# A change to a kernel

A Trainium2 kernel in raw Bass. Each change is traced through the code before it is run; then its result is given, and at the end why.

## The kernel

This version passes the check below. Parts that the changes do not touch are left out, as marked.

~~~python
from contextlib import ExitStack
import numpy as np
import concourse.bass as bass
from concourse import mybir
F32 = mybir.dt.float32
F32R = mybir.dt.float32r
U32 = mybir.dt.uint32
ALU = mybir.AluOpType
ACT = mybir.ActivationFunctionType
AX_X = mybir.AxisListType.X
P = 128
B, NQ, D = 32, 32, 512
S = 257
SE = 258
T = B * NQ
NT = T // P
SEQ = P // NQ
DC = D // P
HALF = 512
NHALF = T // HALF
DH = 64
HH = 8
E0, I0, K0 = 16, 256, 4
# ... lines 24 to 30 stand in the diff
MASKED = -3.4028234663852886e38
LN_EPS = 1e-5
F_SIZE, R_SIZE = 74 * 256, 69 * 256
N_SIZE = 2304
class Links:
    def __init__(self, engine, sem):
        self.engine, self.sem, self.done, self.turn, self.k, self.per = engine, sem, 0, 0, 0, 0
    def enter(self, turn, per):
        self.turn, self.per, self.k = turn * per, per, 0
    def leave(self, turns):
        assert self.k == self.per, (self.k, self.per)
        self.done, self.turn, self.k, self.per = self.done + turns * self.per, 0, 0, 0
    def link(self, instruction):
        instruction.then_inc(self.sem, 1)
        self.k += 1
        self.engine.wait_ge(self.sem, self.turn + (self.done + self.k))
# ... lines 47 to 51 left out
    def take(self, *shape):
        n = int(np.prod(shape))
        at, self.at = self.at, self.at + n + n % 2
        assert self.at <= self.size, ("arena", self.at, self.size)
        ap = self.tensor[:, at:at + n]
        if len(shape) > 1:
            names = "abcd"[:len(shape)]
            ap = ap.rearrange(f"p ({' '.join(names)}) -> p {' '.join(names)}", **dict(zip(names, shape)))
        return ap
def build(nc, d, out):
    with ExitStack() as ctx:
# ... lines 63 to 65 left out
        def sem(name):
            layer_sems.append(nc.alloc_semaphore(name=name))
            return layer_sems[-1]
# ... lines 69 to 83 left out
        ident = sb("ident", [P, P])
# ... lines 85 to 91 left out
        banks = ctx.enter_context(nc.psum_tensor("banks", [P, 8, 512], F32))
        ones, earlier = sb("ones", [P, P], F32R), sb("earlier", [P, P], F32R)
        normed_dram = nc.dram_tensor("normed_scratch", [T, D], F32, kind="Internal").ap()
        vlast_dram = nc.dram_tensor("vlast_scratch", [B, DC, D], F32, kind="Internal").ap()
        def mm3(psum, lh, ll, rh, rl, first=True, last=True):
            pe.matmul(psum, lh, rh, start=first, stop=False)
            pe.matmul(psum, lh, rl, start=False, stop=False)
            return pe.matmul(psum, ll, rh, start=False, stop=last)
        def chunks(ap):
            return ap.rearrange("p (c t) -> p c t", c=DC)
        s_x, s_id = sem("x_loaded"), sem("ident_made")
        with nc.Block() as block:
# ... lines 104 to 108 left out
            def _(eng):
                pool.memset(ident[:], 0.0).then_inc(s_id, 1)
# ... lines 111 to 120 left out
        def row_statistics(eng, sem_added, count, passed, n):
            eng.wait_ge(sem_added, count)
            eng.sem_inc(passed, 1)
            dve.bn_stats(stats[:, n, :], x[:, n, :])
        def layer_norm(tag, affine=None, ahead=None, rows=None):
            f = Area(na, N_SIZE)
            L = 2 if affine else 4
# ... lines 128 to 131 left out
            s_gain, s_stats, s_mom, s_root = (sem(f"{tag}_{n}") for n in ("gain", "statistics", "moments", "root"))
            s_xn, s_turned, s_hi, s_lo, s_links = (sem(f"{tag}_{n}") for n in ("normed", "turned", "high", "low", "links"))
            s_rows = [sem(f"{tag}_rows_stored{u}") for u in range(L)] if rows is not None else None
            with nc.Block() as block:
                @block.sync
                def _(eng):
# ... lines 138 to 140 left out
                    if rows is not None:
                        for u in range(L):
                            eng.sem_inc(s_rows[u], 16)
                        with eng.Fori(0, NT // L) as i:
                            for u in range(L):
                                eng.wait_ge(s_xn, L * i + u + 1)
                                eng.dma_start(rows.rearrange("(t p) d -> t p d", p=P)[L * i + u],
                                              xn[u]).then_inc(s_rows[u], 16)
                        for u in range(L):
                            eng.wait_ge(s_rows[u], 16 + 16 * (NT // L))
# ... lines 151 to 162 left out
                def _(eng):
# ... lines 164 to 179 left out
                    def normalise(n, u, k):
                        eng.wait_ge(s_turned, n + 1)
                        if rows is not None:
                            eng.wait_ge(s_rows[u], 16 * k + 16)
# ... lines 184 to 190 left out
                    def low_part(n, u):
                        eng.wait_ge(s_hi, n + 1)
                        dve.tensor_tensor(xl[:, :, bass.ts(n, P)], chunks(banks[:, u, :]),
                                          xh[:, :, bass.ts(n, P)].bitcast(F32), ALU.subtract).then_inc(s_lo, 1)
                    eng.sem_inc(s_lo, L)
# ... lines 196 to 208 left out
                def _(eng):
# ... lines 210 to 214 left out
                    def high_part(n, u):
                        eng.wait_ge(s_turned, n + 1 + L)
                        act.activation(xh[:, :, bass.ts(n, P)], chunks(banks[:, u, :]), ACT.Copy).then_inc(s_hi, 1)
# ... lines 218 to 229 left out
                def _(eng):
                    eng.sem_inc(s_turned, L)
                    with pe.Fori(0, NT // L) as i:
                        for u in range(L):
# ... lines 234 to 239 left out
                            ins.then_inc(s_turned, 1)
        def split_programs(tag, weights, staging):
            s_ld = [sem(f"{tag}_weight{k}") for k in range(len(weights))]
            s_hi = [sem(f"{tag}_high{k}") for k in range(len(weights))]
            s_w = [sem(f"{tag}_split{k}") for k in range(len(weights))]
# ... lines 245 to 250 left out
            def high(eng, which=range(len(weights))):
                for k in which:
                    eng.wait_ge(s_ld[k], 16)
                    act.activation(weights[k][0], staging[k % slots], ACT.Copy).then_inc(s_hi[k], 1)
            def low(eng, which=range(len(weights))):
                for k in which:
                    hi, lo, _ = weights[k]
                    eng.wait_ge(s_hi[k], 1)
                    pool.tensor_tensor(lo, staging[k % slots], hi.bitcast(F32), ALU.subtract).then_inc(s_w[k], 1)
            return load, high, low, s_w
        def columns(w):
            return w.rearrange("(c p) n -> p c n", p=P)
        def cross_one_head():
# ... lines 264 to 278 left out
            s_ctxT = [sem(f"xa_ctxT{j}") for j in range(SEQ)]
            s_sc, s_bk = sem("xa_scores"), sem("xa_bk_split")
# ... lines 281 to 286 left out
            s_b, s_mm, s_hi, s_out = sem("xa_biases"), sem("xa_product"), sem("xa_high"), sem("xa_taken")
# ... lines 288 to 290 left out
            with nc.Block() as block:
# ... lines 292 to 313 left out
                def _(eng):
# ... lines 315 to 318 left out
                    dve.tensor_tensor(bk_parts[:, :, 1], bk, bk_parts[:, :, 0].bitcast(F32),
                                      ALU.subtract).then_inc(s_bk, 1)
# ... lines 321 to 336 left out
                def _(eng):
                    for j, (h, kind, c) in enumerate(jobs):
# ... lines 339 to 341 left out
                        cols = slice(c * P, (c + 1) * P)
# ... lines 343 to 371 left out
            own, last = f.take(SEQ), [f.take(SEQ) for _ in range(2)]
# ... lines 373 to 375 left out
            s_ctx = [sem(f"xa_ctx{j}") for j in range(SEQ)]
            s_passed, s_cl, s_own, s_last = (sem(f"xa_{n}") for n in ("passed", "last_rows", "own", "p_last"))
            (s_qg, s_bias, s_exp, s_tp, s_pt, s_pv, s_a, s_at, s_ah, s_al, s_o, s_x, s_links) = (
                sem(f"xa_{n}") for n in ("q_tile", "bias", "exp", "p_turned", "p_kept", "pv", "a_kept",
                                         "a_turned", "a_high", "a_low", "out", "x_added", "links"))
            with nc.Block() as block:
                @block.sync
                def _(eng):
                    def load_rows(n):
                        eng.wait_ge(s_pv, SEQ * n + SEQ)
                        eng.dma_start(cl[0:SEQ, :], d["ctxLast"][bass.ds(SEQ * n, SEQ), :]).then_inc(s_cl, 16)
# ... lines 387 to 395 left out
                def _(eng):
                    pool.memset(own, 1.0).then_inc(s_own, 1)
# ... lines 398 to 404 left out
                def _(eng):
                    def q_tile(n, u):
                        eng.wait_ge(s_sc, SEQ * n + SEQ)
                        act.activation(qg[u], qp[:, :, bass.ts(n, P)], ACT.Copy).then_inc(s_qg, 1)
# ... lines 409 to 412 left out
                    def a_high(n, u):
                        eng.wait_ge(s_at, n + 1)
                        act.activation(at[u][0], chunks(banks[:, 6, :]), ACT.Copy).then_inc(s_ah, 1)
                    eng.sem_inc(s_exp, LEAD)
# ... lines 417 to 428 left out
                def _(eng):
                    links = Links(eng, s_links)
                    eng.sem_inc(s_pt, LEAD)
                    eng.sem_inc(s_a, LEAD)
                    eng.sem_inc(s_al, 1)
                    eng.sem_inc(s_x, 1)
# ... lines 435 to 441 left out
                    def last_p(n, u):
                        eng.wait_ge(s_exp, n + 1 + LEAD)
                        dve.tensor_scalar(last[u], own, pr[u][:, S - 1:S], None, ALU.mult).then_inc(s_last, 1)
# ... lines 445 to 449 left out
                    def a_low(n, u):
                        eng.wait_ge(s_ah, n + 1)
                        dve.tensor_tensor(at[u][1], chunks(banks[:, 6, :]), at[u][0].bitcast(F32),
                                          ALU.subtract).then_inc(s_al, 1)
# ... lines 454 to 488 left out
                def _(eng):
                    eng.sem_inc(s_sc, 2 * SEQ)
                    eng.sem_inc(s_pv, SEQ)
# ... lines 492 to 500 left out
                    def turn_p(n, u):
# ... lines 502 to 505 left out
                        pe.transpose(banks[0:SEQ, 2 + u, 2 * P:3 * P], last[u], ident[:]).then_inc(s_tp, 1)
                    def p_ctx(n, u):
                        eng.wait_ge(s_pt, n + 1 + LEAD)
# ... lines 509 to 518 left out
                    def turn_a(n, u):
                        eng.wait_ge(s_a, n + 1 + LEAD)
# ... lines 521 to 549 left out
        def self_attention(tag, low_rank):
# ... lines 551 to 563 left out
            s_c = sem(f"{tag}_constants")
            s_cl = sem(f"{tag}_constant_loads")
            pb = zero_off
            first_half = half_weights(tag, low_rank, 0, HD, EC, f1, r1, rqk, rv)
            if low_rank:
# ... lines 569 to 573 left out
                s_mm, s_hi, s_lo = sem(f"{tag}0_product"), sem(f"{tag}0_high"), sem(f"{tag}0_low")
# ... lines 575 to 599 left out
            if low_rank:
              with nc.Block() as block:
# ... lines 602 to 610 left out
                def _(eng):
                    for j, (h, k) in enumerate(jobs):
                        eng.wait_ge(s_mm, j + 1)
                        act.activation((rqk, rv)[k][0][:, h * HALF:(h + 1) * HALF], banks[:, j, :],
                                       ACT.Copy).then_inc(s_hi, 1)
# ... lines 616 to 637 left out
        def half_weights(tag, low_rank, hh, HD, EC, f1, r1, rqk, rv):
# ... lines 639 to 654 left out
            else:
# ... lines 656 to 658 left out
                def part(k):
# ... lines 660 to 669 left out
        def half_of_heads(tag, low_rank, hh, scale, HD, EC, bo, pb, mask, ss, bqc, bkc, bvb, rqk, rv, buffers, programs,
# ... lines 671 to 676 left out
            s_mm, s_out = sem(f"{name}_qk_product"), sem(f"{name}_qk_taken")
            jobs = [(k, e, h) for k in range(2) for e in range(EC) for h in range(NHALF)]
            NB = 4
            with nc.Block() as block:
# ... lines 681 to 714 left out
                def _(eng):
                    for j, (k, e, h) in enumerate(jobs):
                        if j >= NB:
                            eng.wait_ge(s_out, j - NB + 1)
                        cols, tok = slice(e * P, (e + 1) * P), slice(h * HALF, (h + 1) * HALF)
# ... lines 720 to 736 left out
            (s_g, s_v, s_vg, s_s, s_sh, s_ex, s_pb, s_o, s_oh, s_ol, s_y, s_xa, s_links) = (
                sem(f"{name}_{n}") for n in ("tile", "v", "v_kept", "scores", "shifted", "exp", "p_turned", "o",
                                             "o_high", "o_low", "out", "x_added", "links"))
            s_passed, s_qk, s_vk, s_xb = (sem(f"{name}_{n}") for n in ("passed", "qk_tile", "v_unbiased", "x_biased"))
# ... lines 741 to 751 left out
            def there(n):
                return not isinstance(n, int) or n < NT
            with nc.Block() as block:
# ... lines 755 to 787 left out
                def _(eng):
                    def qk_tile(n, u):
                        eng.wait_ge(s_s, n + 1)
                        act.activation(qg[u], qt[:, :, bass.ts(n, P)], ACT.Copy)
                        act.activation(kg[u], kt[:, :, bass.ts(n, P)], ACT.Copy).then_inc(s_qk, 1)
# ... lines 793 to 795 left out
                    def keep_v(n, u):
                        eng.wait_ge(s_v, n + 1 + LEAD)
                        eng.wait_ge(s_o, n + 1)
                        act.activation(vg[u], chunks(banks[:, 4 * u, :]), ACT.Copy).then_inc(s_vk, 1)
                    def o_high(n, u):
                        eng.wait_ge(s_o, n + 1 + LEAD)
                        act.activation(ot[u][0], chunks(banks[:, 4 * u + 3, :]), ACT.Copy).then_inc(s_oh, 1)
# ... lines 803 to 820 left out
                def _(eng):
                    links = Links(eng, s_links)
                    eng.sem_inc(s_xa, LEAD)
                    def shifted(n, u):
                        bs = banks[:, 4 * u + 1:4 * u + 3, :].rearrange("p k (h t) -> p (k h) t", h=4)
                        eng.wait_ge(s_s, n + 1 + LEAD)
                        eng.sem_inc(s_passed, 1)
# ... lines 828 to 835 left out
                        dve.tensor_tensor(sh[u], ss[u], mx[:, u, :].unsqueeze(2).to_broadcast([P, HH, NQ]),
                                          ALU.subtract).then_inc(s_sh, 1)
                    def o_low(n, u):
                        eng.wait_ge(s_oh, n + 1)
                        dve.tensor_tensor(ot[u][1], chunks(banks[:, 4 * u + 3, :]), ot[u][0].bitcast(F32),
                                          ALU.subtract).then_inc(s_ol, 1)
                    def turned(n, u):
# ... lines 843 to 851 left out
                    def add(n, u):
                        eng.wait_ge(s_y, n + 1)
# ... lines 854 to 872 left out
                def _(eng):
                    eng.sem_inc(s_s, LEAD)
                    eng.sem_inc(s_v, LEAD)
                    eng.sem_inc(s_o, LEAD)
# ... lines 877 to 893 left out
                    def p_v(n, u):
                        eng.wait_ge(s_vg, n + 1)
                        eng.wait_ge(s_pb, n + 1)
                        for h in range(HH):
                            rows = slice(DH * (h % 2), DH * (h % 2) + DH)
# ... lines 899 to 903 left out
                    def output(n, u):
                        eng.wait_ge(s_ol, n + 1)
                        for c in range(EC):
                            ins = mm3(banks[:, 4 * u, :], ot[u][0][:, c, :], ot[u][1][:, c, :], wo[0][:, c, :],
                                      wo[1][:, c, :], c == 0, c == EC - 1)
                        ins.then_inc(s_y, 1)
                    def step(n, u):
                        p_v(n, u)
                        if there(n + 2):
                            scores(n + 2, u)
                        if there(n + 1):
                            values(n + 1, 1 - u)
                        output(n, u)
                    scores(0, 0)
                    scores(1, 1)
                    values(0, 0)
                    all_steps(pe, step)
        class Plan:
            def __init__(self, layer):
                self.layer, self.experts, self.choices = layer, (E0, E1)[layer], (K0, K1)[layer]
                self.routed = (self.choices * T + self.experts * (CAP - 1)) // CAP
                self.shared = layer == 0
                self.kinds = self.choices + self.shared
                self.tiles = self.routed + (T // CAP if self.shared else 0)
                self.units = (I0, I1)[layer] // P
# ... lines 929 to 940 stand in the diff
            lg, sc, sel, t1 = (f.take(NT, E) for _ in range(4))
            r = Area(ra, R_SIZE)
            gate_high, gate_low, kept = r.take(DC, P), r.take(DC, P), r.take(NT, E)
            gt, eq = f.take(NT, E, E), f.take(NT, E, E)
            tri = f.take(E, E)
            gm, gk = f.take(NT, G0), f.take(NT, G0)
            mx, sm, rank = f.take(NT), f.take(NT), f.take(NT, E)
            before, end, first_slot = f.take(E), f.take(E), f.take(NT, E)
            need = [f.take(E) for _ in range(T // CAP)]
            choice_slot, choice_weight = f.take(plan.kinds, NT, E), f.take(plan.kinds, NT, E)
            slot, group, place, bits = (f.take(plan.kinds, NT) for _ in range(4))
            from_zero, ids = f.take(P), f.take(NT)
            in_block, in_place = r.take(KN, H), r.take(KN, P)
            tile_end, tile_expert = f.take(plan.tiles, E), f.take(plan.tiles)
            s_ld, s_tri, s_clear, s_gate, s_mm, s_act, s_in, s_kept, s_spread, s_links = (
                sem(f"{tag}_{n}") for n in ("gate", "earlier", "cleared", "gate_split", "products", "activated", "shifted",
                                            "kept", "spread", "links"))
            def compare(links, v, n, dst):
# ... lines 959 to 962 left out
                own = v.unsqueeze(3).to_broadcast([P, NT, n, n])
                dve.tensor_tensor(a4, other, own, ALU.is_gt)
                links.link(dve.tensor_tensor(b4, other, own, ALU.is_equal))
# ... lines 966 to 975 left out
            def gate_highs(eng, which):
                if which:
                    eng.wait_ge(s_ld, 32 if layer == 0 else 16)
                    act.activation(gate_high, gate, ACT.Copy).then_inc(s_gate, 1)
            def gate_lows(eng, _):
# ... lines 981 to 987 left out
                pool.iota(ids, [[P, NT]], base=0, channel_multiplier=1, **exact).then_inc(s_tri, 1)
                eng.wait_ge(s_gate, 1)
                pool.tensor_tensor(gate_low, gate, gate_high.bitcast(F32), ALU.subtract).then_inc(s_gate, 1)
            layer_norm(norm, ahead=((load_gate, gate_highs, gate_lows), (0,), (0,)), rows=normed_dram)
            with nc.Block() as block:
                @block.scalar
                def _(eng):
                    eng.wait_ge(s_mm, 1)
                    act.activation(logits[0:E].rearrange("e (h t) -> e h t", h=NHALF), banks[0:E, 4:4 + NHALF, :],
                                   ACT.Copy).then_inc(s_act, 1)
# ... lines 998 to 1005 left out
                def _(eng):
# ... lines 1007 to 1019 left out
                    else:
# ... lines 1021 to 1023 left out
                        dve.tensor_tensor(t1, sel, mx.unsqueeze(2).to_broadcast([P, NT, E]),
                                          ALU.subtract).then_inc(s_in, 1)
                        eng.wait_ge(s_act, 2)
                    compare(links, sel, E, rank)
                    dve.tensor_scalar(kept, rank, float(K), None, ALU.is_lt).then_inc(s_kept, 1)
                    if layer == 0:
                        weight = sc
                    else:
                        eng.wait_ge(s_kept, 1)
# ... lines 1033 to 1044 left out
                    tiles = need[-1]
# ... lines 1046 to 1064 left out
                    for k in range(plan.kinds):
                        own = slice(k * NT, (k + 1) * NT)
                        dve.tensor_tensor(in_place[:, own, :], from_zero.unsqueeze(1).to_broadcast([P, NT, P]),
                                          place[:, k, :].unsqueeze(2).to_broadcast([P, NT, P]), ALU.is_equal)
                        part, shape = in_block[:, own, :], [P, NT, H]
# ... lines 1070 to 1078 left out
                    if plan.shared:
                        links.link(dve.memset(tile_expert[:, plan.routed:plan.tiles], float(E)))
                    dve.tensor_copy(plan.expert.bitcast(U32), tile_expert)
                    eng.wait_ge(s_mm, 4)
                    dve.tensor_copy(plan.token.bitcast(U32), banks[:, 3, 0:H])
                @block.tensor
                def _(eng):
                    eng.wait_ge(s_gate, 2)
                    for h in range(NHALF):
                        tok = slice(h * HALF, (h + 1) * HALF)
                        for c in range(DC):
                            ins = mm3(banks[:, 4 + h, :], gate_high[:, c, :], gate_low[:, c, :], xh[:, c, tok],
# ... lines 1091 to 1093 left out
                    for t in range(NT):
                        ins = pe.transpose(banks[:, 0, t * E:(t + 1) * E], logits[0:E, t * P:(t + 1) * P], ident[0:E, 0:E])
                    ins.then_inc(s_mm, 1)
                    eng.wait_ge(s_kept, 1)
                    before_own = banks[:, 1, 0:NT * E].rearrange("p (t e) -> p t e", e=E)
                    for t in range(NT):
                        pe.matmul(banks[:, 2, 0:E], ones[:], kept[:, t, :], start=t == 0, stop=t == NT - 1)
                    pe.matmul(before_own, earlier[:], kept, start=True, stop=False)
                    for t in reversed(range(NT - 1)):
                        ins = pe.matmul(before_own[:, t + 1:NT, :], ones[:], kept[:, t:t + 1, :]
                                        .to_broadcast([P, NT - 1 - t, E]), start=False, stop=t == 0)
                    ins.then_inc(s_mm, 1)
                    for m in range(KN):
                        if m % NT == 0:
                            eng.wait_ge(s_spread, m // NT + 1)
                        ins = pe.matmul(banks[:, 3, 0:H], in_place[:, m, :], in_block[:, m, :], start=m == 0,
                                        stop=m == KN - 1)
                    ins.then_inc(s_mm, 1)
        def experts(tag, plan, w, to=None):
            U, TILES, W = plan.units, plan.tiles, WEIGHT_BUFFERS
# ... lines 1114 to 1133 stand in the diff
            LAST = 2 * PAIRED + 2
            TURN = U - 2
            QUARTER = NT // 2
            spare = (F_SIZE - f.at) // D
            EARLY = 24 if plan.shared else 0
            yt = [Area(fa, F_SIZE, F_SIZE - D * (m + 1)).take(D) for m in range(spare)]
            yt += [part[:, m // 2, m % 2 * D:(m % 2 + 1) * D].bitcast(F32) for part in (xh, xl) for m in range(2 * DC)]
            assert EARLY <= len(yt)
            yt += [Area(fa, F_SIZE, plan.at + D * m).take(D) for m in range((F_SIZE - plan.at) // D - spare - 1)]
            yt += [Area(ra, R_SIZE, D * m).take(D).bitcast(F32) for m in range(max(0, plan.kinds * NT - len(yt)))]
            s_got = [gather_sem(f"{tag}_y_rows{m}") for m in range(plan.choices * 2)]
            if plan.shared:
                s_got += [sem(f"{tag}_shared_y_rows{m}") for m in range(2)]
            s_links = sem(f"{tag}_sum_links")
            sum_links = Links(dve, s_links)
            def y_rows(m):
                k, t = divmod(m, NT)
                pool.indirect_dma_start(yt[m], None, y_dram[0:CAP * plan.routed, :], bass.IndirectOffsetOnAxis(
                    ap=plan.slot.bitcast(U32)[:, k, t:t + 1], axis=0)).then_inc(s_got[m // QUARTER], 16)
            def add_rows(eng, which):
                sum_links.engine = eng
                for m in which:
                    k, t = divmod(m, NT)
                    if m % QUARTER == 0:
                        eng.wait_ge(s_got[m // QUARTER], 16 * QUARTER)
                    ins = dve.scalar_tensor_tensor(x[:, t, :], yt[m], plan.weight[:, k, t:t + 1], x[:, t, :],
                                                   ALU.mult, ALU.add)
                    if m % QUARTER == QUARTER - 1:
                        sum_links.link(ins)
                        if k == plan.choices - 1 and plan.layer == 0:
                            for tile in range(t + 1 - QUARTER, t + 1):
                                dve.bn_stats(stats[:, tile, :], x[:, tile, :])
# ... lines 1166 to 1175 left out
            def there(n, limit):
                return not isinstance(n, int) or n < limit
            def late(kinds):
                return [m for half in range(2) for k in kinds
                        for m in range(k * NT + half * QUARTER, k * NT + (half + 1) * QUARTER)]
            def wait_stored(eng, tiles):
                for u in range(2):
                    eng.wait_ge(s_stored[u], 16 + 16 * ((tiles + 1 - u) // 2))
            with nc.Block() as block:
                @block.sync
                def _(eng):
                    def tile(j, u, i):
                        e = eng.value_load(plan.expert.bitcast(U32)[0:1, bass.ds(j, 1)], min_val=0,
                                           max_val=w.shape[0] // U - 1)
                        for q in range(U):
                            n, b = U * j + q, (U * u + q) % W
                            eng.wait_ge(s_wp, n + 1)
                            eng.wait_ge(s_wd, n + 1)
                            eng.dma_start(st[b], w[e * U + q]).then_inc(s_ld[b], 16)
                    all_tiles(eng, tile)
                    wait_stored(eng, TILES)
                    if plan.shared:
                        for m in range(plan.choices * NT, plan.kinds * NT):
                            at = CAP * plan.routed + P * (m - plan.choices * NT)
                            eng.dma_start(yt[m], y_dram[at:at + P, :]).then_inc(s_got[m // QUARTER], 16)
                    if to is not None:
                        s_out = sem("x_stored")
                        for half in range(2):
                            eng.wait_ge(s_links, (half + 1) * plan.choices)
                            own = slice(half * QUARTER, (half + 1) * QUARTER)
                            eng.dma_start(to[:, own, :], x[:, own, :]).then_inc(s_out, 16)
                        eng.wait_ge(s_out, 32)
                @block.gpsimd
                def _(eng):
# ... lines 1210 to 1224 stand in the diff
                    gather(1, 1)
                    for n in range(W - 1):
                        weights_low(n, n)
                    gather(2, 0)
                    def tile(j, u, i):
                        for q in range(U):
                            if there(U * j + q + W - 1, POOL_UNITS):
                                weights_low(U * j + q + (W - 1), (U * u + q + W - 1) % W)
                            if q == TURN and there(j + 3, TILES):
                                gather(j + 3, 1 - u)
                    all_tiles(eng, tile)
                    if plan.shared:
                        wait_stored(eng, plan.routed)
                        for m in range(EARLY):
                            y_rows(m)
                    wait_stored(eng, TILES)
                    for m in late(range(plan.choices)):
                        if m >= EARLY:
                            y_rows(m)
                @block.scalar
                def _(eng):
                    def weights_high(n, b, k):
                        eng.wait_ge(s_ld[b], 16 * k + 16)
                        eng.wait_ge(s_y, n + 1)
# ... lines 1249 to 1270 stand in the diff
                    for n in range(W - 1):
                        weights_high(n, n, 0)
                        if n == 0:
                            rows_high(0, 0)
                    def tile(j, u, i):
# ... lines 1276 to 1285 stand in the diff
                    all_tiles(eng, tile, lambda: act.activation(table, epst[:], ACT.Silu))
                    keep_y(TILES, TILES % 2, TILES // 2)
                    wait_stored(eng, TILES)
                @block.vector
                def _(eng):
                    def weights_low(n, b):
# ... lines 1292 to 1310 stand in the diff
                        if n == 0:
                            rows_low(0, 0)
                    def tile(j, u, i):
# ... lines 1314 to 1365 stand in the diff
                            n = U * j + q
# ... lines 1367 to 1378 stand in the diff
            f, r = Area(fa, F_SIZE), Area(ra, R_SIZE)
            qt, bvb, bob = f.take(DC, T), f.take(D), f.take(D)
            bqc, bkc, own = f.take(DC), f.take(DC), f.take(4)
            qblk = [f.take(DC, P) for _ in range(2)]
            stg = [f.take(DC, SE) for _ in range(2)]
            f2 = f.at
            staging = [f.take(DC, D) for _ in range(3)]
            lastT, vl = f.take(DC, B), f.take(DC, D)
            wk, wv, wo = ((r.take(DC, D), r.take(DC, D)) for _ in range(3))
            r2 = r.at
            wq = r.take(DC, D), r.take(DC, D)
            load, high, low, s_w = split_programs("xb", [
                (*wq, columns(d["L1_xattn_W_Q"])), (*wv, columns(d["L1_xattn_W_V"])),
                (*wk, columns(d["L1_xattn_W_K"])), (*wo, columns(d["L1_xattn_W_O"]))], staging)
            layer_norm("nd", ahead=((load, high, low), (0, 1, 2), (0,)))
            s_b, s_mm, s_out, s_vl = sem("xb_biases"), sem("xb_product"), sem("xb_taken"), sem("xb_last_v")
            s_own, s_zero = sem("xb_own_heads"), sem("xb_zeros")
            s_ld = [sem(f"xb_ctx{u}") for u in range(2)]
# ... lines 1397 to 1399 left out
            with nc.Block() as block:
# ... lines 1401 to 1418 left out
                def _(eng):
# ... lines 1420 to 1423 left out
                    pool.memset(own, 1.0).then_inc(s_own, 1)
# ... lines 1425 to 1435 left out
                def _(eng):
                    eng.wait_ge(s_b, 80)
                    for j, job in enumerate(jobs):
                        eng.wait_ge(s_mm, j + 1)
                        if job is None:
                            eng.wait_ge(s_zero, 1)
                            for c in range(DC):
                                cols = slice(c * P, (c + 1) * P)
# ... lines 1444 to 1450 left out
                def _(eng):
                    eng.wait_ge(s_w[0], 1)
                    for j, job in enumerate(jobs):
# ... lines 1454 to 1462 left out
                        else:
                            e, h = job
                            cols, tok = slice(e * P, (e + 1) * P), slice(h * HALF, (h + 1) * HALF)
# ... lines 1466 to 1478 left out
            s_vld = [sem(f"xb_vlast{u}") for u in range(2)]
            (s_ch, s_cl, s_kp, s_vp, s_k, s_v, s_qb, s_sc, s_bias, s_ex, s_rinv, s_pn, s_t, s_ta, s_td, s_pv,
             s_o, s_oh, s_ol, s_y, s_x, s_links) = (
                sem(f"xb_{n}") for n in (
# ... lines 1483 to 1485 left out
            s_passed = sem("xb_passed")
            SC = 2
            T0, T1 = 6, 7
            with nc.Block() as block:
# ... lines 1490 to 1503 left out
                def _(eng):
                    eng.sem_inc(s_cl, LEAD)
                    def ctx_low(n, u):
                        eng.wait_ge(s_ch, n + 1)
                        pool.tensor_tensor(cx[u][1], stg[u], cx[u][0].bitcast(F32), ALU.subtract).then_inc(s_cl, 1)
                    def step(m, u, after):
                        eng.wait_ge(s_sc, m + 1)
                        shape = [P, DC, 4, NQ]
                        pool.tensor_tensor(qblk[u].rearrange("p c (h q) -> p c h q", h=4),
                                           qt[:, :, bass.ts(m, NQ)].unsqueeze(2).to_broadcast(shape),
                                           own.unsqueeze(1).unsqueeze(3).to_broadcast(shape), ALU.mult).then_inc(s_qb, 1)
# ... lines 1515 to 1528 left out
                def _(eng):
                    def ctx_high(half, n, u):
# ... lines 1531 to 1533 left out
                        act.activation(cx[u][0], stg[u], ACT.Copy).then_inc(s_ch, 1)
# ... lines 1535 to 1547 left out
                    def keep_p(n):
                        eng.wait_ge(s_t, 3 * n + 1)
                        act.activation(pt[:, 0, :], banks[:, T0, :], ACT.Copy).then_inc(s_ta, 1)
                        eng.wait_ge(s_t, 3 * n + 3)
                        act.activation(pt[0:DC, 2, 0:P], banks[0:DC, 0, 0:P], ACT.Copy).then_inc(s_ta, 1)
# ... lines 1553 to 1561 left out
                    def tile_out(g):
                        eng.wait_ge(s_o, SEQ * g + (SEQ + 1))
                        eng.wait_ge(s_y, g + 1)
                        act.activation(oh, ot, ACT.Copy).then_inc(s_oh, 1)
                    eng.sem_inc(s_ta, LEAD)
# ... lines 1567 to 1578 left out
                def _(eng):
                    links = Links(eng, s_links)
                    def keep_v(m, u):
                        for k in range(2):
                            eng.wait_ge(s_vp, 2 * m + (k + 1 + LEAD))
# ... lines 1584 to 1586 left out
                    def tops(m, u):
                        eng.wait_ge(s_sc, m + 1 + LEAD)
# ... lines 1589 to 1593 left out
                    def step(g, j, after):
# ... lines 1595 to 1602 left out
                        eng.wait_ge(s_pv, n + 1 + LEAD)
# ... lines 1604 to 1608 left out
                    def tile_out(g):
                        eng.wait_ge(s_oh, g + 1)
                        dve.tensor_tensor(ol, ot, oh.bitcast(F32), ALU.subtract).then_inc(s_ol, 1)
                        links.link(dve.tensor_tensor(x[:, g, :], x[:, g, :], bob, ALU.add))
                        eng.wait_ge(s_y, g + 2)
                        dve.tensor_tensor(x[:, g, :], banks[:, T0, :], x[:, g, :], ALU.add).then_inc(s_x, 1)
                        row_statistics(eng, s_x, g + 2, s_passed, g)
                    eng.sem_inc(s_x, 1)
                    eng.sem_inc(s_o, 1)
# ... lines 1618 to 1630 left out
                def _(eng):
                    eng.sem_inc(s_vp, 2)
                    eng.sem_inc(s_y, 1)
                    eng.sem_inc(s_sc, LEAD)
                    eng.sem_inc(s_pv, LEAD)
                    def keys_values(m, u, before=None):
                        eng.wait_ge(s_cl, m + 1 + LEAD)
# ... lines 1638 to 1640 left out
                        for e in range(DC):
                            if e >= 2:
                                eng.wait_ge(s_k, DC * m + (e - 1))
                            cols = slice(e * P, (e + 1) * P)
# ... lines 1645 to 1665 left out
                    def turn(g, j, after):
# ... lines 1667 to 1678 left out
                        pe.transpose(banks[0:DC, 0, 0:P], pr[u][:, :, S - 1], ident[:]).then_inc(s_t, 1)
                    def p_v(g, j):
                        n, u = SEQ * g + j, j % 2
                        eng.wait_ge(s_ta, 2 * n + 2 + LEAD)
# ... lines 1683 to 1685 left out
                        for c in range(DC):
                            cols = slice(c * P, (c + 1) * P)
# ... lines 1688 to 1700 left out
                    def tile_out(g):
# ... lines 1702 to 1705 left out
                        ins.then_inc(s_y, 1)
# ... lines 1707 to 1738 left out
        if stage != "F":
            s_out = sem("x_stored")
# ... lines 1741 to 1745 left out
def layouts(i):
    def t(w):
        return np.swapaxes(w, -1, -2)
    def units(up1, up2, down):
        def up(w):
            return w.reshape(-1, P, DC, P).transpose(0, 3, 2, 1).reshape(-1, P, D)
# ... lines 1752 to 1792 left out
~~~

## The check

Each version is built for the chip and then run in the instruction-level simulator with its race detector on. The run must end, and the outputs must be finite and agree with the reference within bounds. A version can fail by a data race, a semaphore race, a deadlock, NaN or inf, wrong values, a read of memory that it has not written, or a refusal by the build. The simulator fills memory that was never written with NaN and refuses most reads of bytes that still belong to an earlier tile. The race detector takes semaphore waits and drains, with what follows from them, as order. Queue order serves between TensorE's matmuls and transposes, except in the row-tile case below; on another engine it does not order a compute instruction's write after an earlier compute instruction's read, whatever the distance. It also counts as data races, when nothing orders them, two engines on one PSUM bank and 32-partition quadrant, reads included; two matmuls from different row tiles of one tiling mode into one bank and quadrant; and two Pool instructions in which different Q7 cores both read or both write the same 16 partitions, the cores being counted from each operand's start partition. A wait on an engine's compute instruction covers its earlier compute instructions. Most reads of SBUF or PSUM bytes last written under another tensor's name are refused, padding included.

## Change 1, to the kernel above

~~~diff
--- before.py
+++ after.py
@@ -24,7 +24,7 @@
 G0, GK0 = 4, 2
 E1, I1, K1 = 8, 1024, 2
 XH, XD = 16, 32
-CAP = 2 * P
+CAP = P
 WEIGHT_BUFFERS = 4
 LEAD = 2
 FAR = 1e30
@@ -929,12 +929,13 @@
                 f = Area(fa, F_SIZE)
                 self.slot = f.take(self.kinds, NT)
                 self.weight = f.take(self.kinds, NT)
-                self.token = f.take(2 * self.tiles)
+                self.columns = self.tiles + self.tiles % 2
+                self.token = f.take(self.columns)
                 self.expert = f.take(self.tiles)
                 self.at = f.at
         def routing(tag, plan, norm):
             layer, E, K = plan.layer, plan.experts, plan.choices
-            KN, H = plan.kinds * NT, 2 * plan.tiles
+            KN, H = plan.kinds * NT, plan.columns
             f = Area(fa, F_SIZE, plan.at)
             gate, gbias = f.take(DC, P), f.take(E)
             logits = f.take(T)
@@ -1114,20 +1115,24 @@
             total = U * TILES
             y_dram = nc.dram_tensor(f"{tag}_y_scratch", [TILES * CAP, D], F32, kind="Internal").ap()
             f, r = Area(fa, F_SIZE, plan.at), Area(ra, R_SIZE)
-            st = [f.take(3, D) for _ in range(W)]
+            st = [f.take(3 * D) for _ in range(W)]
             sg, hf = ([f.take(CAP) for _ in range(2)] for _ in range(2))
-            xt, ys = ([f.take(2, D) for _ in range(2)] for _ in range(2))
-            ids, table = [f.take(2) for _ in range(2)], f.take(1)
-            wh, wl = ([r.take(3, D) for _ in range(W)] for _ in range(2))
+            xt, ys = ([f.take(D) for _ in range(2)] for _ in range(2))
+            ids, table = [f.take(1) for _ in range(2)], f.take(1)
+            wh, wl = ([r.take(3 * D) for _ in range(W)] for _ in range(2))
             hh_, hl = ([r.take(CAP) for _ in range(2)] for _ in range(2))
             gh, gl = ([r.take(DC, CAP) for _ in range(2)] for _ in range(2))
+            def up_part(w, c):
+                return w[:, 0:2 * D].rearrange("p (k n) -> p k n", k=2)[:, :, c * P:(c + 1) * P]
             s_ld = [sem(f"{tag}_loaded{b}") for b in range(W)]
             s_rows = [gather_sem(f"{tag}_rows{u}") for u in range(2)]
             s_stored = [sem(f"{tag}_stored{u}") for u in range(2)]
-            (s_wh, s_wp, s_wd, s_h, s_sg, s_hf, s_hh, s_hl, s_y, s_kept, s_ids, s_passed, s_turned, s_xh, s_xl) = (
-                sem(f"{tag}_{n}") for n in ("w_high", "w_low_pool", "w_low_vector", "h_products", "silu", "h", "h_high",
-                                            "h_low", "y", "y_kept", "ids", "passed", "turned", "x_high", "x_low"))
-            HB, YB, XB = 0, 2, 4
+            (s_wh, s_wp, s_wd, s_h, s_sg, s_hf, s_ht, s_hh, s_hl, s_y, s_kept, s_ids, s_passed, s_turned, s_xh, s_xl) = (
+                sem(f"{tag}_{n}") for n in ("w_high", "w_low_pool", "w_low_vector", "h_products", "silu", "h", "h_turned",
+                                            "h_high", "h_low", "y", "y_kept", "ids", "passed", "turned", "x_high",
+                                            "x_low"))
+            HB, YB, XB, TB = 0, 2, 4, 6
+            POOLED = 3 * D // 2
             PEELED = 3
             PAIRED = (TILES - PEELED) // 2 - 1
             assert (TILES - PEELED) % 2 == 0 and (2 * U) % W == 0
@@ -1210,15 +1215,15 @@
                     def gather(j, u):
                         eng.wait_ge(s_turned, j + 1)
                         eng.sem_inc(s_passed, 1)
-                        pool.tensor_copy(ids[u].bitcast(U32), plan.token.bitcast(U32)[:, bass.ts(j, 2)]).then_inc(s_ids, 1)
+                        pool.tensor_copy(ids[u].bitcast(U32), plan.token.bitcast(U32)[:, bass.ds(j, 1)]).then_inc(s_ids, 1)
                         eng.wait_ge(s_ids, j + 1)
                         eng.sem_inc(s_passed, 1)
-                        for s in range(2):
-                            pool.indirect_dma_start(xt[u][:, s, :], None, normed_dram, bass.IndirectOffsetOnAxis(
-                                ap=ids[u].bitcast(U32)[:, s:s + 1], axis=0)).then_inc(s_rows[u], 16)
+                        pool.indirect_dma_start(xt[u], None, normed_dram, bass.IndirectOffsetOnAxis(
+                            ap=ids[u].bitcast(U32), axis=0)).then_inc(s_rows[u], 16)
                     def weights_low(n, b):
                         eng.wait_ge(s_wh, n + 1)
-                        pool.tensor_tensor(wl[b][:, 0:2, :], st[b][:, 0:2, :], wh[b][:, 0:2, :].bitcast(F32),
+                        own = slice(0, POOLED)
+                        pool.tensor_tensor(wl[b][:, own], st[b][:, own], wh[b][:, own].bitcast(F32),
                                            ALU.subtract).then_inc(s_wp, 1)
                     eng.sem_inc(s_wp, W)
                     gather(0, 0)
@@ -1249,22 +1254,18 @@
                         act.activation(wh[b], st[b], ACT.Copy).then_inc(s_wh, 1)
                     def rows_high(j, u):
                         eng.wait_ge(s_turned, j + 1 + LEAD)
-                        act.activation(gh[u].rearrange("p c (s t) -> p s c t", s=2),
-                                       banks[:, XB:XB + 2, :].rearrange("p s (c t) -> p s c t", c=DC),
-                                       ACT.Copy).then_inc(s_xh, 1)
+                        act.activation(gh[u], chunks(banks[:, XB, :]), ACT.Copy).then_inc(s_xh, 1)
                     def keep_y(j, u, i):
                         eng.wait_ge(s_y, U * j + W)
                         eng.wait_ge(s_stored[1 - u], 16 * (i + u))
-                        act.activation(ys[1 - u], banks[:, YB:YB + 2, :], ACT.Copy).then_inc(s_kept, 1)
+                        act.activation(ys[1 - u], banks[:, YB + 1 - u, :], ACT.Copy).then_inc(s_kept, 1)
                         eng.wait_ge(s_kept, j + 1)
-                        eng.dma_start(y_dram.rearrange("(j s p) d -> j p s d", s=2, p=P)[j - 1],
+                        eng.dma_start(y_dram.rearrange("(j p) d -> j p d", p=P)[j - 1],
                                       ys[1 - u]).then_inc(s_stored[1 - u], 16)
                     def hidden(n, b):
                         eng.wait_ge(s_h, n + 1)
+                        eng.wait_ge(s_hf, n + 1)
                         act.activation(sg[b], banks[:, HB + b, 0:CAP], ACT.Silu).then_inc(s_sg, 1)
-                        eng.wait_ge(s_hf, n + 1 + LEAD)
-                        eng.wait_ge(s_y, n + (W - 1))
-                        act.activation(hh_[b], hf[b], ACT.Copy).then_inc(s_hh, 1)
                     eng.sem_inc(s_kept, 1)
                     for u in range(2):
                         eng.sem_inc(s_stored[u], 16)
@@ -1276,10 +1277,10 @@
                         for q in range(U):
                             n = U * j + q
                             hidden(n, q % 2)
+                            if q == TURN and there(j + 1, TILES):
+                                rows_high(j + 1, 1 - u)
                             if q == 0 and not (isinstance(j, int) and j == 0):
                                 keep_y(j, u, i)
-                            if q == TURN and there(j + 1, TILES):
-                                rows_high(j + 1, 1 - u)
                             if there(n + W - 1, total):
                                 ahead = U * u + q + W - 1
                                 weights_high(n + (W - 1), ahead % W, (2 * U // W) * i + ahead // W)
@@ -1292,19 +1293,18 @@
                         eng.wait_ge(s_wh, n + 1)
                         if not there(n, POOL_UNITS):
                             eng.wait_ge(s_wp, POOL_UNITS + W)
-                            dve.tensor_tensor(wl[b][:, 0:2, :], st[b][:, 0:2, :], wh[b][:, 0:2, :].bitcast(F32),
+                            dve.tensor_tensor(wl[b][:, 0:POOLED], st[b][:, 0:POOLED], wh[b][:, 0:POOLED].bitcast(F32),
                                               ALU.subtract).then_inc(s_wp, 1)
-                        dve.tensor_tensor(wl[b][:, 2, :], st[b][:, 2, :], wh[b][:, 2, :].bitcast(F32),
+                        own = slice(POOLED, 3 * D)
+                        dve.tensor_tensor(wl[b][:, own], st[b][:, own], wh[b][:, own].bitcast(F32),
                                           ALU.subtract).then_inc(s_wd, 1)
                     def rows_low(j, u):
                         eng.wait_ge(s_xh, j + 1)
-                        for s in range(2):
-                            cols = slice(s * P, (s + 1) * P)
-                            ins = dve.tensor_tensor(gl[u][:, :, cols], chunks(banks[:, XB + s, :]),
-                                                    gh[u][:, :, cols].bitcast(F32), ALU.subtract)
-                        ins.then_inc(s_xl, 1)
+                        dve.tensor_tensor(gl[u], chunks(banks[:, XB, :]), gh[u].bitcast(F32),
+                                          ALU.subtract).then_inc(s_xl, 1)
                     eng.sem_inc(s_wd, W)
                     eng.sem_inc(s_hf, LEAD)
+                    eng.sem_inc(s_hl, LEAD)
                     eng.sem_inc(s_xl, 1)
                     for n in range(W - 1):
                         weights_low(n, n)
@@ -1314,52 +1314,60 @@
                         for q in range(U):
                             n, b = U * j + q, q % 2
                             eng.wait_ge(s_sg, n + 1)
+                            eng.wait_ge(s_ht, n + 1)
                             dve.tensor_tensor(hf[b], banks[:, HB + b, CAP:2 * CAP], sg[b], ALU.mult).then_inc(s_hf, 1)
-                            eng.wait_ge(s_hh, n + 1)
-                            dve.tensor_tensor(hl[b], hf[b], hh_[b].bitcast(F32), ALU.subtract).then_inc(s_hl, 1)
                             if q == TURN and there(j + 1, TILES):
                                 rows_low(j + 1, 1 - u)
+                            eng.wait_ge(s_ht, n + 1 + LEAD)
+                            eng.wait_ge(s_y, n + (W - 1))
+                            dve.tensor_copy(hh_[b], banks[:, TB + b, 0:CAP]).then_inc(s_hh, 1)
+                            eng.wait_ge(s_hh, n + 1)
+                            dve.tensor_tensor(hl[b], banks[:, TB + b, 0:CAP], hh_[b].bitcast(F32),
+                                              ALU.subtract).then_inc(s_hl, 1)
                             if there(n + W - 1, total):
                                 weights_low(n + (W - 1), (U * u + q + W - 1) % W)
-                            if plan.shared and isinstance(j, int) and j == TILES - 1:
-                                add_rows(eng, range(q * QUARTER, (q + 1) * QUARTER))
+                            if plan.shared and isinstance(j, int) and j >= TILES - 2:
+                                part = U * (j - TILES + 2) + q
+                                add_rows(eng, range(part * QUARTER, (part + 1) * QUARTER))
                     all_tiles(eng, tile)
                     if plan.shared:
-                        add_rows(eng, range(U * QUARTER, EARLY // QUARTER * QUARTER))
+                        add_rows(eng, range(2 * U * QUARTER, EARLY // QUARTER * QUARTER))
                         add_rows(eng, range(plan.choices * NT, plan.kinds * NT))
                     add_rows(eng, [m for m in late(range(plan.choices)) if m >= EARLY // QUARTER * QUARTER])
                 @block.tensor
                 def _(eng):
                     eng.sem_inc(s_y, W)
                     eng.sem_inc(s_turned, LEAD)
+                    eng.sem_inc(s_ht, LEAD)
                     def turn(j, u, i):
-                        eng.wait_ge(s_rows[u], 32 * i + 32)
+                        eng.wait_ge(s_rows[u], 16 * i + 16)
                         eng.wait_ge(s_xl, j + 1)
-                        for s in range(2):
-                            for c in range(DC):
-                                cols = slice(c * P, (c + 1) * P)
-                                ins = pe.transpose(banks[:, XB + s, cols], xt[u][:, s, cols], ident[:])
+                        for c in range(DC):
+                            cols = slice(c * P, (c + 1) * P)
+                            ins = pe.transpose(banks[:, XB, cols], xt[u][:, cols], ident[:])
                         ins.then_inc(s_turned, 1)
-                    def up(n, j, u, q, b):
-                        if q == 0:
-                            eng.wait_ge(s_xl, j + 2)
-                        eng.wait_ge(s_wp, n + 1 + W)
-                        eng.wait_ge(s_hf, n + 1)
-                        for k in range(2):
-                            for c in range(DC):
-                                cols = slice(c * P, (c + 1) * P)
-                                ins = mm3(banks[:, HB + q % 2, k * CAP:(k + 1) * CAP], wh[b][:, k, cols], wl[b][:, k, cols],
-                                          gh[u][:, c, :], gl[u][:, c, :], c == 0, c == DC - 1)
-                        ins.then_inc(s_h, 1)
-                    def down(n, j, q, b):
+                    def up(n, j, u, q, b, which):
+                        if 0 in which:
+                            if q == 0:
+                                eng.wait_ge(s_xl, j + 2)
+                            eng.wait_ge(s_wp, n + 1 + W)
+                            eng.wait_ge(s_wd, n + 1 + W)
+                            eng.wait_ge(s_hf, n + 1)
+                        for c in which:
+                            ins = mm3(banks[:, HB + q % 2, 0:2 * CAP], gh[u][:, c, :], gl[u][:, c, :], up_part(wh[b], c),
+                                      up_part(wl[b], c), c == 0, c == DC - 1)
+                        if DC - 1 in which:
+                            ins.then_inc(s_h, 1)
+                    def turn_h(n, q):
+                        eng.wait_ge(s_hf, n + 1 + LEAD)
                         eng.wait_ge(s_hl, n + 1)
-                        eng.wait_ge(s_wd, n + 1 + W)
-                        if q == 0:
-                            eng.wait_ge(s_kept, j + 1)
-                        for s in range(2):
-                            cols = slice(s * P, (s + 1) * P)
-                            ins = mm3(banks[:, YB + s, :], hh_[q % 2][:, cols], hl[q % 2][:, cols], wh[b][:, 2, :],
-                                      wl[b][:, 2, :], q == 0, q == U - 1)
+                        pe.transpose(banks[:, TB + q % 2, 0:CAP], hf[q % 2], ident[:]).then_inc(s_ht, 1)
+                    def down(n, j, u, q, b):
+                        eng.wait_ge(s_hl, n + 1 + LEAD)
+                        if q == 0 and not (isinstance(j, int) and j == 0):
+                            eng.wait_ge(s_kept, j)
+                        ins = mm3(banks[:, YB + u, :], hh_[q % 2], hl[q % 2], wh[b][:, 2 * D:3 * D], wl[b][:, 2 * D:3 * D],
+                                  q == 0, q == U - 1)
                         ins.then_inc(s_y, 1)
                     def tile(j, u, i):
                         for q in range(U):
@@ -1367,12 +1375,20 @@
                             if q == TURN and there(j + 1, TILES):
                                 turn(j + 1, 1 - u, i + u)
                             if q < U - 1:
-                                up(n + 1, j, u, q + 1, (U * u + q + 1) % W)
+                                following = (n + 1, j, u, q + 1, (U * u + q + 1) % W)
                             elif there(j + 1, TILES):
-                                up(n + 1, j + 1, 1 - u, 0, (U * u + q + 1) % W)
-                            down(n, j, q, (U * u + q) % W)
+                                following = (n + 1, j + 1, 1 - u, 0, (U * u + q + 1) % W)
+                            else:
+                                following = None
+                            if following:
+                                up(*following, FIRST)
+                            turn_h(n, q)
+                            if following:
+                                up(*following, REST)
+                            down(n, j, u, q, (U * u + q) % W)
+                    FIRST, REST = range(0, 2), range(2, DC)
                     turn(0, 0, 0)
-                    up(0, 0, 0, 0, 0)
+                    up(0, 0, 0, 0, 0, range(DC))
                     all_tiles(eng, tile)
         def cross_heads():
             scale = float(XD) ** -0.5
~~~

### Trace

1. Hunks in order.
- `CAP` goes from 256 to 128.
- `Plan` gets `columns`; `token` and `H` use it.
- The `experts` areas are resized: `st`, `wh`, `wl` become flat 1536, and `xt`, `ys`, `ids` halve. New names are `up_part`, `s_ht`, `TB` = 6 and `POOLED` = 768.
- `gather` issues one indirect DMA of 16. The Pool/DVE split of the low parts moves to column 768.
- ACT: `rows_high` reads bank 4 and `keep_y` reads `YB + 1 - u`. `hidden` loses the `hh_` copy, and `rows_high` moves before `keep_y`.
- DVE: `hh_` and `hl` now come from bank `TB + b`, and `add_rows` spreads over the last two tiles.
- PE: `turn` fills one bank and `up` produces tokens by hidden. `turn_h` is new, and `down` writes `YB + u`.

2. Counts. Layer 0: routed = (4096 + 16·127)//128 = 47, plus 8 shared, so TILES = 55. 52 is even, PAIRED = 25 and LAST = 52. Layer 1: (2048 + 8·127)//128 = 23, 20 is even, PAIRED = 9. `(2 * U) % W` is 4%4 and 16%4, both 0. The assertions hold.

3. Columns. H is 56 in layer 0 and 24 in layer 1. `token` is 56 wide and `dve.tensor_copy(plan.token..., banks[:, 3, 0:H])` writes all of it, the odd pad included. The lines that turn `CAP` into slots, `need` and `group` are left out; `need` now has 8 entries, matching up to 8 tiles per expert. No printed line ties it to 4.

4. Space. Layer 0 `plan.at` = 40+40+56+56 = 192. `f` adds 6144 + 512 + 2048 + 4 + 2, reaching 8902 of 18944. `r` is 12288 + 512 + 2048 = 14848 of 17664. `spare` = 10042//512 = 19, so the tail rows start at 9216, above 8902. The first 35 `yt` lie in spare, `xh` and `xl`, which covers EARLY = 24. Later `yt` overlap `st`, but their DMAs follow `wait_stored(TILES)`, which follows all `down` work and hence both low parts.

5. Weights. `up` in `layouts` orders columns as c·128 + hidden, so `up_part` picks gate and up columns of chunk c, shape [P,2,128], against 256 output columns in one bank. The element counts agree. `st[b]` is now [P,1536] and is filled from `w[e * U + q]`; that tensor's declared shape is left out, so strict shape acceptance cannot be settled from the page. Pool writes 0:768 and DVE 768:1536. `up` now waits `s_wp` and `s_wd` at n+1+4, with 4 seeded, so both parts of unit n are complete. `down` follows `up` on PE and needs no further wait.

6. Is reuse of weight buffers safe? `weights_high(n+3)` waits `s_y >= n+4`; the seed of 4 means `down(n-1)` is done, and unit n-1 had the same buffer. `st[b]` reloads after both lows of n-4, which themselves followed ACT's read.

7. Gathers. `gather(0,0)` passes on the seed `s_turned` = 2. `gather(2,0)` needs 3, that is `turn(0)`, the last reader of `xt[0]`. `turn(1,1,0)` waits `s_rows[1] >= 16`, and `turn(2,0,1)` waits `s_rows[0] >= 32`, the second DMA. In layer 0 the last, `gather(54)`, needs 55, so `turn(52)`, made in tile 51. Index shape [P,1] suits the 128 gathered rows.

8. The single XB bank: `turn(j)` waits `s_xl >= j+1`, seed 1, so `rows_low(j-1)` has read bank 4, and it followed `rows_high(j-1)` through `s_xh`. `gh[1-u]` is rewritten after `turn(j+1)`, behind every `up` of tile j-1 on PE.

9. HB, `sg`, `hf`. ACT waits `s_hf >= n+1`, seed 2, so `hf(n-2)` has consumed `sg[b]`. DVE waits `s_ht >= n+1`, so `turn_h(n-2)` has read `hf[b]`. `up(n+2)` waits `s_hf >= n+3`, which is `hf(n)`; that came after Silu(n), so no reader shares the bank.

10. TB, `hh_`, `hl`. `turn_h(n)` waits `s_hf >= n+3` for its data and `s_hl >= n+1`, meaning `hl(n-2)` finished reading `TB+b`. DVE waits `s_ht >= n+3`, then `s_y >= n+3`, so `down(n-2)` is done. That also orders the DVE write of `hh_[b]` after its own earlier read by `hl(n-2)`, because `down(n-2)` waited for `s_hl`. The `s_hh` wait separates copy and subtraction. `down(n)` waits `s_hl >= n+3`. Each DVE operation has at most one PSUM input.

11. Does the interleaving damage a sum? `turn_h` lands in bank 6 or 7 while `up` accumulates in 0 or 1 and `down` in 2 or 3. The PSUM page of the Trainium skill confines clearing to the written bank, so open groups keep their bits.

12. Y banks. `down` of tile j, q=0, waits `s_kept >= j`. `keep_y(j-1)` brings it to j and has read tile j-2 from the same bank. Tile 1 passes on the seed with bank 3 unused. Final `keep_y(55, 1, 27)` waits 16·28 = 448, and buffer 0 then has 27 stores plus the seed, exactly 448.

13. Deadlock, layer 0, unit n with q=0 (TURN = 0). ACT does `hidden(n)`, then `rows_high(j+1)`, which needs `turn(j+1)`, first on PE in this unit. `keep_y(j)` needs `down(n-1)`, which needs `hl(n-1)`, finished without ACT's current unit. PE's `up(n+1)` needs `hf(n-1)`, and `turn_h(n)` needs `hf(n)`, fed by `hidden(n)`. With q=1, `up` for tile j+1 needs `rows_low(j+1)`, which DVE issues before its `s_ht` wait. The chain moves forward. With U = 8, TURN = 6, the same chain holds.

14. Early sums at j = 53. DVE unit 106 waits for four early gathers. By then it has completed `weights_low(109)`, the last unit. Pool needs at most `weights_high(109)`, issued by ACT in unit 106, which depends on `down(105)`, then stores through tile 46. None depends on a later DVE unit. `POOL_UNITS` is left out; any value up to 110 gives this result. Parts 0 to 3 cover m 0..15, then 16..23, then 32..39, then 24..31: all 40 once, with statistics taken at k = 3, last.

15. DVE `tensor_copy` into the F32R `hh_` must round as ACT did. `hl` is taken from the same `hh_`, so the pair still sums to h.

16. Weighing. No printed wait leaves a hazard, and capacities and counts agree. The riskiest new access is the DVE rewrite of `hh_[b]` and `hl[b]`, closed by `eng.wait_ge(s_y, n + (W - 1))`. What remains is shape acceptance of the flat `st[b]` and the unseen slot arithmetic. The forecast is that the version passes.

Verdict before the run: it passes the check (chance of passing: 77 in 100).

### Result

The version passed the check. It also gave the right result on a Trainium2 chip.

## Why change 1 passed

A near version deadlocked:

~~~text
DeadlockException: Deadlock detected!
simulate(): machine quiescent with 27 timeline(s) still parked — deadlock:
  core 0 I-14258: parked on SemWait { wait: SyncWait { sync_type: semaphore, id: 101, ant_name: Some("ea_w_low_vector"), wait_mode: sem_ge_reg, wait_value: None, wait_reg: Some("SP_tmp_4317") }, receive_overhead_ns: 0 }
  core 0 I-4465: parked on SemWait { wait: SyncWait { sync_type: semaphore, id: 255, ant_name: Some("ea_w_high"), wait_mode: sem_ge_imm, wait_value: Some(5), wait_reg: None }, receive_overhead_ns: 35 }
[cut]
~~~

From that version to this one:

~~~diff
--- before.py
+++ after.py
@@ -1305,4 +1305,5 @@
                     eng.sem_inc(s_wd, W)
                     eng.sem_inc(s_hf, LEAD)
+                    eng.sem_inc(s_hl, LEAD)
                     eng.sem_inc(s_xl, 1)
                     for n in range(W - 1):
~~~

The new `turn_h` and `hl` form a ring. PE waits `eng.wait_ge(s_hl, n + 1)` before it turns h into bank `TB + q % 2`. DVE waits `eng.wait_ge(s_ht, n + 1 + LEAD)` before the copy and subtraction that raise `s_hl`. At n = 0, PE needs `s_hl` at 1, while the first DVE increment needs `s_ht` at 3, which is its seed of 2 plus `turn_h(0)`. Only `eng.sem_inc(s_hl, LEAD)` breaks the ring. It admits units 0 and 1, and unit 2 then waits for `hl(0)`, the last reader of its bank. `down(n)` waits `n + 1 + LEAD`, so the seed cannot stand in for real data.

The near version differs by that line alone. There `turn_h(0)` never issues, so neither `hl(0)` nor `down(0)` happens and `s_y` stays at 4. PE is parked before the second part of `up(1)`, so `s_h` never reaches 2 and ACT parks in `hidden(1)`. It never reaches `weights_high(4)`, which would need `s_y` at 5 anyway, so `s_wh` stops at 4. The message shows a wait for `ea_w_high` at 5, which is `weights_low(4)`, likely the Pool one. The wait on `ea_w_low_vector` is likely the sync queue's reload of a later unit. Both are downstream; the printed part does not name the `s_hl` wait. The rule comes from the code: a wait must be reachable by a seed or by an increment that does not depend on it.

The trace in hindsight. The forecast was right. Step 10 decided it: it pairs each wait with the right earlier unit, and its `hl(n-2)` already assumes the seed of 2. But it neither quotes `eng.sem_inc(s_hl, LEAD)` nor runs units 0 and 1, where the near version stops. Step 13 omits the `s_hl` wait of `turn_h` from its chain. Its words "before its s_ht wait" are loose rather than false: DVE has two such waits in each unit, and in the unit that issues it `rows_low(j+1)` stands after the one at `n + 1` and before the one at `n + 1 + LEAD`; the chain still moves. The other counts hold, including 47 and 23 routed tiles, 8902, 14848 and 448. Steps 3 and 5 left slot arithmetic and the shape of `w` open on unprinted lines, and step 15 assumed the F32R rounding; the passing result settles all three for this case.

To carry over. When a change adds a stage that hands a double buffer back and forth between two engines, run units 0 and 1 by hand and find the seed for each buffer-free wait. Then check that the data wait is offset by the same seed.
